# A change to a kernel

A Trainium2 kernel in raw Bass. Each change is traced through the code before it is run; then its result is given, and at the end why.

## The inputs

From the reference program:

~~~python
kernel_name = 'mk_cond_resid_d2_seqx_r8_a7a738'
~~~

The reference program's inputs, by name, type and shape:

~~~text
x: float32 [32, 128, 128]
condB_tauraws: float32 [32]
cond_256: float32 [32, 32]
condB_bn2: float32 [32]
cond_1024: float32 [32, 128]
itok_Sx32_0_1023: int32 [128, 32]
condB_uprev: float32 [32]
mask_SxS_bk0: bool [128, 128]
mask_Sx32_bk1: bool [128, 32]
L0_cond_tau_ctx: float32 []
L0_cond_Wg: float32 [128, 256]
L0_cond_bg: float32 [128]
L0_cond_Wn1: float32 [32, 128]
L0_cond_bn1: float32 [32]
L0_cond_Wsoma: float32 [128, 128]
L0_cond_bsoma: float32 [128]
L0_cond_Wtemp: float32 [128, 128]
L0_cond_btemp: float32 [128]
L0_cond_Wout: float32 [128, 128]
L0_cond_gamma: float32 [128]
L0_cond_beta: float32 [128]
L1_cond_Wq: float32 [128, 128]
L1_cond_bq: float32 [128]
L1_cond_Wk: float32 [128, 128]
L1_cond_bk: float32 [128]
L1_cond_Wv: float32 [128, 128]
L1_cond_bv: float32 [128]
L1_cond_Wo: float32 [128, 128]
L1_cond_bo: float32 [128]
~~~

## The kernel

This version passes the check below. Parts that the changes do not touch are left out, as marked.

~~~python
from contextlib import ExitStack
import numpy as np
import concourse.bass as bass
from concourse import mybir
F32 = mybir.dt.float32
BF16 = mybir.dt.bfloat16
I32 = mybir.dt.int32
U8 = mybir.dt.uint8
ALU = mybir.AluOpType
ACT = mybir.ActivationFunctionType
AX_X = mybir.AxisListType.X
P = 128
B = 32
GB = 4
G = B // GB
W = GB * P
D = 32
Q = 8
NCH = P // Q
NJ = NCH * D // P
H = 16
DH = P // H
K_SPARSE = 32
TERMS_Q = (0, 1, 0, 2, 1, 0)
TERMS_K = (0, 0, 1, 0, 1, 2)
NT = len(TERMS_Q)
KR = NT * DH
SLOT = 64
NU = H // 2
NZ = H // 4
BIG = 1.0e30
NT_RING = 8
SHIFTED_BY_POOL = (0, 1, 3)
SCALE = float(1.0 / np.sqrt(np.float32(DH)))
WCOLS = ["wg_x", "wg_ctx", "wsoma", "wtemp", "wout", "wq", "wk", "wv", "wo"]
COLS = ["bg", "bsoma", "btemp", "bq", "bk", "bmod", "bn1", "tau4"]
C_WN1 = len(COLS)
C_BLEND = C_WN1 + D
C_COLS = C_BLEND + D
R_TAU = 4 * P
R_U = R_TAU + D + 1
R_END = R_U + B
C_LT, C_LTM = 0, P
C_A = 2 * P
C_AM = C_A + NCH * D
C_P = C_AM + NCH * D
C_PM = C_P + D
# ... lines 48 to 54 stand in the diff
             "dense_lam", "cnt_one", "cnt_none"]
ACT_STEPS = ["exp_tau", "softplus", "lt", "exp_blend", "decay_p", "apow", "decay_a", "exp_u", "w_b3", "w_a1", "w_a3"]
def vec(name):
    return VEC_STEPS.index(name) + 1
def scal(name):
    return ACT_STEPS.index(name) + 1
def build(nc, x, w, wn2, cols, rows, consts, ident_in, idx, masks, out):
    with ExitStack() as ctx:
        def sb(name, shape, dt=F32):
            return ctx.enter_context(nc.sbuf_tensor(name, shape, dt))
        def sem(name):
            return ctx.enter_context(nc.semaphore(name))
        ident_sb = sb("ident_sb", [P, P])
# ... lines 68 to 74 stand in the diff
        bl = cols_sb[:, C_BLEND:C_BLEND + D]
        rows_sb = sb("rows_sb", [P, R_END])
        gamma, beta, bo, bv = [rows_sb[:, k * P:k * P + P] for k in range(4)]
        lt = sb("lt", [P, P])
        decay_a = sb("decay_a", [P, NCH, D])
        decay_p = sb("decay_p", [P, D])
        half_bw = sb("half_bw", [P, P])
        lag_a = sb("lag_a", [P, Q, P], BF16)
        lag_b = sb("lag_b", [P, Q, P], BF16)
        mod_pa = [sb(f"mod_pa{u}", [P, W], BF16) for u in range(2)]
        mod_pb = [sb(f"mod_pb{u}", [P, W], BF16) for u in range(2)]
        neg_lc = sb("neg_lc", [P, P])
        not_prior = sb("not_prior", [P, P])
        count_none = sb("count_none", [P, P])
        cnt1 = sb("count_min1", [P, P])
        lncnt = sb("lncnt", [P, P])
        use_b = sb("use_b", [P, B])
        dense_lam = sb("dense_lam", [P, B])
        hb = sb("hb", [P, 5])
        idx_i = sb("idx_i", [P, K_SPARSE], I32)
        masks_sb = sb("masks_sb", [P, P + K_SPARSE], U8)
        idx_m = sb("idx_m", [P, K_SPARSE])
        ident_b = sb("ident_b", [P, P], BF16)
        key_no = sb("key_no", [P, P])
        table_probe = sb("table_probe", [P, 1])
        lam, not_use = sb("lam", [P, B])[:], sb("not_use", [P, B])[:]
        idx_f, im_f = sb("idx_f", [P, K_SPARSE])[:], sb("im_f", [P, K_SPARSE])[:]
        x1b_all = sb("x1b_all", [P, B, P])
        v_all = sb("v_all", [P, B, P])
        q_parts = sb("q_parts", [P, 3, B * P], BF16)
        k_parts = sb("k_parts", [P, 3, B * P], BF16)
        stats = sb("stats", [P, 2, GB, 6])
        moments = sb("moments", [P, 2, GB, 2])
        vareps = sb("vareps", [P, 2, GB])
        rstd = sb("rstd", [P, 2, GB])
        minus_half = sb("minus_half", [P, GB])
        neg_max = sb("neg_max", [P, 2, H])
        rden = sb("rden", [P, 2, H])
        ARENA = 47 * W
        arena = sb("arena", [P, ARENA])
        at = [0]
        def take(n):
            at[0] += n
            assert at[0] <= ARENA, at[0]
            return arena[:, at[0] - n:at[0]]
        xT, th, ctxT, thd, bh = [], [], [], [], []
        somaT, h1T, modT, gT, gn, modn, mod_a, prod = [], [], [], [], [], [], [], []
        for u in range(2):
            four = take(4 * W)
            bh.append(four.rearrange("p (j n) -> p j n", j=NJ))
            xT.append(four[:, 0:W])
            th.append(four[:, W:2 * W])
            ctxT.append(four[:, 2 * W:3 * W])
            thd.append(four[:, 3 * W:4 * W])
# ... lines 129 to 135 stand in the diff
            prod.append([take(W), take(W)])
            modn.append(take(P))
# ... lines 138 to 144 stand in the diff
        one_hot = arena[:, at[0]:at[0] + K_SPARSE * P // 2].bitcast(BF16).rearrange("p (j k) -> p j k", k=P)
        x1T = take(W)
        qk_f = [take(W), take(W)]
        rest = take(W)
        crn, temporalT, tg, sg, ln = gn, [p[1] for p in prod], modT, gT, acc
        mod_rest = [p[0] for p in prod]
        vx = [take(H * D).rearrange("p (h e) -> p h e", h=H) for _ in range(2)]
        nbias = [take(P) for _ in range(2)]
        dtmp = take(P)
        attn = [take(P) for _ in range(2)]
        attnT = [take(P) for _ in range(2)]
        at[0] = 0
        def take_stack():
            return [take(NU * W // 2).bitcast(BF16).rearrange("p (n t) -> p n t", n=NU) for _ in range(2)]
        stack = [take_stack()]
        prob = [take(W) for _ in range(4)]
        probT = [take(W) for _ in range(4)]
        neg_t = [take(W) for _ in range(NT_RING)]
        yout = [take(W).rearrange("p (b c) -> p b c", b=GB) for _ in range(2)]
        oT = [take(W) for _ in range(2)]
        stack.append(take_stack())
        assert at[0] <= last_at
        c_sb = mod_a[1][:, 0:C_END]
        assert C_END <= 4 * W
        pr = bh[1].rearrange("p j n -> p (j n)")
        nt = D + 2
        sp_a, sp_b, sp_c, sp_d, lna = [pr[:, 64 * k:64 * k + nt] for k in range(5)]
        bl_e, bl_m, bl_s, bl_r, bl_4 = pr[:, 320:352], pr[:, 352:353], pr[:, 353:354], pr[:, 354:355], pr[:, 384:512]
        exp_lt, exp_p, apow = pr[:, 640:768], pr[:, 768:800], pr[:, 800:808]
        arg_a = pr[:, 1024:1536]
        exp_a = pr[:, 1536:2048]
        tau34 = sb("tau34", [P, nt])
        weights = arena[:, weights_at:weights_at + 2 * Q * P]
        w_lag = weights[:, 0:Q * P].rearrange("p (q c) -> p q c", q=Q)
        w_rest = weights[:, Q * P:2 * Q * P].rearrange("p (q c) -> p q c", q=Q)
        w_mid = sb("w_mid", [P, Q, P], BF16)
        ps = [ctx.enter_context(nc.psum_tensor(f"ps{u}", [P, 4, W], F32)) for u in range(2)]
# ... lines 182 to 188 stand in the diff
            "cross_ps cross_ready crossT_ps temporal_ready temp_ps temp_tanh mixed_ready out_ps aggr_begun "
            "stats_ready moments_ready vareps_ready rstd_ready centred xb_ready x1_ready x1b_ready "
            "x1T_ps x1T_ready q_ps k_ps v_ps qk_f_ready part1_ready rest1_ready part2_ready part3_ready v_stored "
            "counts_ps table_loaded stack_loaded0 stack_loaded1 logits_begun score_ps negt_ready shifted prob_ready probT_ps "
            "probT_ready pv_ps oT_ready on_ps rden_ready attn_ready attnT_ps attnT_ready y_ps y_ready "
            "y_stored0 y_stored1 lncnt_ready neg_lc_ready v_copied bias_a bias_ready vx_zeroed ")
        s = {n: sem(n) for n in names.split()}
        block = ctx.enter_context(nc.Block())
        def at_start(i, m, before):
            return isinstance(i, int) and 2 * i + m < before
        def grp(i, m, k=1, c=0):
            return i * (2 * k) + (m * k + c)
        def group_cols(i, m):
            return bass.ds(i * (2 * W) + m * W, W)
        def group_rows(i, m):
            return bass.ds(i * (2 * GB) + m * GB, GB)
        def by_row(ap):
            return ap.rearrange("p (b c) -> p b c", b=GB)
        def each_row(ap):
            return ap.unsqueeze(1).broadcast_to([P, GB, P])
        def pipeline(eng, front, step, end):
            front(0, 0)
            for m in range(3):
                step(0, m)
            with eng.Fori(1, G // 2 - 1) as i:
                step(i, 1)
                step(i, 2)
            end()
        x_v = x.rearrange("b t c -> t b c")
        out_v = out.rearrange("b t c -> t b c")
        LAST = G // 2 - 1
        NB2 = 2 * GB
        PEELED = 4
        def row_no(i, n):
            return NB2 * i + n if isinstance(i, int) else PEELED
        def over_rows(eng, step):
            for n in range(PEELED):
                step(0, n)
            with eng.Fori(0, B // NB2 - 1) as i:
                for n in range(PEELED, PEELED + NB2):
                    step(i, n)
            for n in range(PEELED, NB2):
                step(B // NB2 - 1, n)
        EXPS = [1 if z in SHIFTED_BY_POOL else 4 for z in range(NZ)]
        def exps_of(i, c):
            return i * (sum(EXPS) * NB2) + (sum(EXPS) * (c // NZ) + sum(EXPS[:c % NZ]))
        def shifts_of(i, c):
            n = len(SHIFTED_BY_POOL)
            return i * (n * NB2) + (n * (c // NZ) + sum(z in SHIFTED_BY_POOL for z in range(c % NZ)))
        @block.sync
# ... lines 239 to 246 stand in the diff
            for u in range(2):
                sp.sem_inc(s[f"y_stored{u}"], 16)
            def load_x(i, m):
                sp.wait_ge(s["ctx_ps"], grp(i, m, 1, -1))
                sp.wait_ge(s["xb_ready"], grp(i, m, 1, -1))
                sp.dma_start(by_row(xn[m % 2]), x_v[:, group_rows(i, m), :]).then_inc(s[f"x_loaded{m % 2}"], 16)
            with sp.Fori(0, G // 2 - 1) as i:
                for m in (2, 3):
                    load_x(i, m)
            def load_stack(i, u):
                for which, (parts, terms) in enumerate(((q_parts, TERMS_Q), (k_parts, TERMS_K))):
                    for n, part in enumerate(terms):
                        for slot in range(2):
                            r0 = slot * SLOT + n * DH
                            dst = stack[u][which][r0:r0 + DH, :, :]
                            src = parts[slot * SLOT:(slot + 1) * SLOT, part, group_cols(i, u)]
                            sp.dma_start(dst, src).then_inc(s[f"stack_loaded{u}"], 16)
            def store(i, u):
                sp.wait_ge(s["y_ready"], i * NB2 + GB * (u + 1))
                sp.dma_start(out_v[:, group_rows(i, u), :], yout[u]).then_inc(s[f"y_stored{u}"], 16)
            sp.wait_ge(s["cross_ps"], G - 1)
            load_stack(0, 0)
            sp.wait_ge(s["out_ps"], G)
            sp.wait_ge(s["ctx_ps"], G)
            sp.wait_ge(s["xb_ready"], G)
            sp.wait_ge(s["x1b_ready"], G)
            load_stack(0, 1)
            sp.wait_ge(s["part3_ready"], 2 * G)
            with sp.Fori(0, G // 2 - 1) as i:
                for u in range(2):
                    sp.wait_ge(s["score_ps"], i * (NZ * NB2) + NZ * GB * (u + 1))
                    load_stack(i + 1, u)
                    store(i, u)
            for u in range(2):
                store(G // 2 - 1, u)
            sp.wait_ge(s["y_stored0"], 16 + 16 * G // 2)
            sp.wait_ge(s["y_stored1"], 16 + 16 * G // 2)
        @block.tensor
        def _(pe):
            pe.wait_ge(s["small_loaded"], 48)
            def four(out_bank, lhs, rhs, done):
                for b in range(GB):
                    cs = slice(b * P, b * P + P)
                    mm = pe.matmul(out_bank[:, cs], lhs(cs), rhs(cs), start=True, stop=True)
                mm.then_inc(s[done], 1)
            def turned(out_bank, src, done):
                for b in range(GB):
                    cs = slice(b * P, b * P + P)
                    mm = pe.transpose(out_bank[:, cs], src[:, cs], ident)
                mm.then_inc(s[done], 1)
            def f_x(i, m):
                u = m % 2
                pe.wait_ge(s[f"x_loaded{u}"], i * 16 + 16 * (m // 2 + 1))
                if not at_start(i, m, 2):
                    pe.wait_ge(s["temporal_ready"], grp(i, m, 1, -1))
                turned(bank(u, 0), xn[u], "xT_ps")
            def f_context(i, m):
                u = m % 2
                if at_start(i, m, 1):
                    pe.wait_ge(s["vec_step"], vec("lt"))
                four(bank(u, 1), lambda cs: xn[u][:, cs], lambda cs: lt[:], "ctx_ps")
# ... lines 308 to 314 stand in the diff
                u = m % 2
                pe.matmul(bank(u, 2), wt["wg_x"], xT[u], start=True, stop=False)
                pe.wait_ge(s["ctx_ready"], grp(i, m, 1, 1))
                pe.matmul(bank(u, 2), wt["wg_ctx"], ctxT[u], start=False, stop=True).then_inc(s["wg_ps"], 1)
            def f_hidden(i, m):
# ... lines 320 to 330 stand in the diff
                pe.sem_inc(s["modn_begun"], 1)
                for b in range(GB):
                    mm = pe.transpose(bank(u, 1)[:, b * D:b * D + D], modT[u][0:D, b * P:b * P + P], ident[0:D, 0:D])
                mm.then_inc(s["modn_ps"], 1)
            def f_gated(i, m):
                u = m % 2
                pe.wait_ge(s["gated_ready"], grp(i, m, 1, 1))
                turned(bank(u, 2), gT[u], "gn_ps")
            def f_lags(i, m, lags):
                u = m % 2
                for lag in lags:
                    if lag == 0:
                        pe.wait_ge(s["soma_ready"], grp(i, m, 1, 1))
                        pe.wait_ge(s["mod_part3"], grp(i, m, 1, 1))
                        pe.wait_ge(s["mod_part1b"], grp(i, m, 1, 1))
                        if at_start(i, m, 1):
                            pe.wait_ge(s["vec_step"], vec("w_b2"))
                            pe.wait_ge(s["act_step"], scal("w_a3"))
                    if lag == 1:
                        pe.wait_ge(s["modn_ready"], grp(i, m, 1, 1))
                    if lag >= 2:
                        pe.wait_ge(s["prod_ready"], grp(i, m, Q, lag - 1))
                    pe.matmul(bank(u, lag % 2), lag_a[:, lag, :], mod_pa[u][:], start=True, stop=False)
                    pe.matmul(bank(u, lag % 2), lag_b[:, lag, :], mod_pb[u][:], start=False, stop=True)\
                        .then_inc(s["lag_ps"], 1)
            def b_states(i, m, blocks):
                u = m % 2
                for j in blocks:
                    if j == 0:
                        pe.wait_ge(s["gn_ready"], grp(i, m, 1, 1))
                    if j == 0 and not at_start(i, m, 2):
                        pe.wait_ge(s["v_stored"], grp(i, m, 1, -1))
                        pe.wait_ge(s["qk_f_ready"], grp(i, m, 2, -2))
                    if j == 1 and at_start(i, m, 2) and not at_start(i, m, 1):
                        pe.wait_ge(s["vec_step"], vec("cnt_none"))
                    if j >= 2:
                        pe.wait_ge(s["bh_ready"], grp(i, m, NJ, j - 1))
                    for b in range(GB):
                        if j == 0:
                            pe.wait_ge(s["mod_a_ready"], grp(i, m, GB, b + 1))
                        cs = slice(b * P, b * P + P)
                        mm = pe.matmul(bank(u, 2 + j % 2)[:, cs], mod_a[u][:, b * W + j * P:b * W + j * P + P],
                                       gn[u][:, cs], start=True, stop=True)
                    mm.then_inc(s["state_ps"], 1)
            def b_cross(i, m):
# ... lines 376 to 378 left out
                for j in range(NJ):
                    mm = pe.matmul(bank(u, 0)[32 * j:32 * j + 32, :], decay_p[:], bh[u][:, j, :],
                                   start=True, stop=True)
                mm.then_inc(s["cross_ps"], 1)
# ... lines 383 to 390 left out
            def b_out(i, m):
                u = m % 2
                if at_start(i, m, 1):
                    pe.wait_ge(s["vec_step"], vec("w_out"))
                pe.wait_ge(s["mixed_ready"], grp(i, m, 1, 1))
                four(bank(u, 3), lambda cs: sg[u][:, cs], lambda cs: wt["wout"], "out_ps")
            def c_x1T(i, m):
# ... lines 398 to 400 left out
                pe.wait_ge(s["centred"], grp(i, m, GB, GB))
# ... lines 402 to 414 left out
            def c_v(i, m):
                u = m % 2
                pe.wait_ge(s["qk_f_ready"], grp(i, m, 2, 1))
                four(bank(u, 2), lambda cs: x1T[:, cs], lambda cs: wt["wv"], "v_ps")
            def front(i, m):
                f_x(i, m)
                f_soma(i, m)
                pe.wait_ge(s["vec_step"], vec("blend_4"))
                pe.transpose(bank(1, 0)[:, 0:P], bl_4, ident).then_inc(s["blend_turned"], 1)
# ... lines 424 to 430 left out
            def step(i, m):
# ... lines 432 to 439 left out
                if not at_start(i, m, 1):
# ... lines 441 to 444 left out
                if not at_start(i, m, 1):
                    c_q(i, m - 1)
                b_crossT(i, m)
                if not at_start(i, m, 1):
# ... lines 449 to 452 left out
                if not at_start(i, m, 1):
# ... lines 454 to 457 left out
                if at_start(i, m, 1):
                    pe.wait_ge(s["vec_step"], vec(f"hot{K_SPARSE - 1}"))
                    for j in range(K_SPARSE):
                        mm = pe.matmul(bank(1, 3)[:, 0:P], ident_b[:], one_hot[:, j, :],
                                       start=(j == 0), stop=(j == K_SPARSE - 1))
                    mm.then_inc(s["counts_ps"], 1)
# ... lines 464 to 477 left out
            def scores(i, n, z):
                u, b = n // GB % 2, n % GB
# ... lines 480 to 488 left out
                for k in range(4):
                    r0, tile = SLOT * (z % 2), 4 * (z // 2) + k
                    mm = pe.matmul(ps[0][:, c % 2, k * P:k * P + P],
                                   stack[u][0][r0:r0 + KR, tile, b * P:b * P + P],
                                   stack[u][1][r0:r0 + KR, tile, b * P:b * P + P], start=True, stop=True)
                mm.then_inc(s["score_ps"], 1)
            def turn(i, n, z):
# ... lines 496 to 502 left out
                for k in range(4):
                    mm = pe.transpose(ps[0][:, 2 + c % 2, k * P:k * P + P], prob[c % 4][:, k * P:k * P + P], ident)
                mm.then_inc(s["probT_ps"], 1)
            def values(i, n, z):
# ... lines 507 to 514 left out
                for k in range(4):
                    mm = pe.matmul(ps[1][32 * k:32 * k + 32, n % 2, z * P:z * P + P], vx[n % 2][:, 4 * z + k, :],
                                   probT[c % 4][:, k * P:k * P + P], start=True, stop=True)
                mm.then_inc(s["pv_ps"], 1)
            def turn_o(i, n):
# ... lines 520 to 524 left out
                for z in range(NZ):
                    mm = pe.transpose(ps[1][:, 2, z * P:z * P + P], oT[n % 2][:, z * P:z * P + P], ident)
                mm.then_inc(s["on_ps"], 1)
# ... lines 528 to 560 left out
            for z in (NZ - 2, NZ - 1):
                values(i, NB2 - 1, z)
            turn_attn(i, NB2 - 2)
            project(i, NB2 - 2)
            turn_o(i, NB2 - 1)
            turn_attn(i, NB2 - 1)
            project(i, NB2 - 1)
        @block.scalar
        def _(act):
            act.wait_ge(s["x1b_ready"], 1)
            act.activation(table_probe[:], minus_half[:, 0:1], ACT.Exp).then_inc(s["table_loaded"], 1)
            act.wait_ge(s["small_loaded"], 48)
            act.wait_ge(s["vec_step"], vec("neg_abs_tau"))
            act.activation(sp_b, sp_a, ACT.Exp).then_inc(s["act_step"], 1)
            act.wait_ge(s["act_step"], scal("exp_tau"))
            act.activation(sp_c, sp_b, ACT.Ln, bias=1.0).then_inc(s["act_step"], 1)
            def f_x(i, m):
                u = m % 2
                act.wait_ge(s["xT_ps"], grp(i, m, 1, 1))
                act.activation(xT[u], bank(u, 0), ACT.Copy).then_inc(s["xT_ready"], 1)
            def f_context(i, m):
                u = m % 2
                act.wait_ge(s["ctx_ps"], grp(i, m, 1, 1))
                act.activation(ctxT[u], bank(u, 1), ACT.Copy).then_inc(s["ctx_ready"], 1)
            def f_dense(i, m):
                u = m % 2
                act.wait_ge(s["soma_ps"], grp(i, m, 1, 1))
                act.activation(somaT[u], bank(u, 0), ACT.Gelu, bias=col["bsoma"]).then_inc(s["soma_ready"], 1)
                if at_start(i, m, 1):
                    act.wait_ge(s["vec_step"], vec("mod_bias"))
# ... lines 591 to 597 stand in the diff
                act.wait_ge(s["modT_ps"], grp(i, m, 1, 1))
                act.activation(thd[u], bank(u, 1), ACT.Tanh, bias=hb[:, 2:3], scale=0.5).then_inc(s["modT_tanh"], 1)
            def f_modulation_n(i, m):
                u = m % 2
                act.wait_ge(s["modn_ps"], grp(i, m, 1, 1))
                act.activation(modn[u], bank(u, 1)[:, 0:P], ACT.Copy).then_inc(s["modn_ready"], 1)
                act.wait_ge(s["modT_ready"], grp(i, m, 1, 1))
                act.activation(mod_pb[u][64:96, :], modT[u][64:96, :], ACT.Copy).then_inc(s["mod_part1b"], 1)
            def f_gated(i, m):
                u = m % 2
                act.wait_ge(s["gn_ps"], grp(i, m, 1, 1))
                act.activation(gn[u], bank(u, 2), ACT.Copy).then_inc(s["gn_ready"], 1)
            def b_cross(i, m):
                u = m % 2
                act.wait_ge(s["cross_ps"], grp(i, m, 1, 1))
                act.activation(crn[u], bank(u, 0), ACT.Copy).then_inc(s["cross_ready"], 1)
            def b_gate(i, m):
                u = m % 2
                act.wait_ge(s["temp_ps"], grp(i, m, 1, 1))
                act.activation(tg[u], bank(u, 2), ACT.Tanh, bias=hb[:, 1:2], scale=0.5).then_inc(s["temp_tanh"], 1)
            def c_x1T(i, m):
                u = m % 2
                act.wait_ge(s["x1T_ps"], grp(i, m, 1, 1))
                if at_start(i, m, 1):
                    act.wait_ge(s["counts_ps"], 1)
                else:
                    act.wait_ge(s["v_ps"], grp(i, m, 1, 0))
                act.activation(x1T, bank(u, 3), ACT.Copy).then_inc(s["x1T_ready"], 1)
            def c_qk(i, m):
                u = m % 2
                for n, (done, args) in enumerate((("q_ps", dict(bias=hb[:, 3:4], scale=-SCALE)),
                                                  ("k_ps", dict(bias=hb[:, 4:5])))):
                    if not at_start(i, m, 1):
# ... lines 631 to 636 left out
            def front(i, m):
                f_x(i, m)
                act.wait_ge(s["const_loaded"], 16)
                act.wait_ge(s["vec_step"], vec("log_decay"))
                act.activation(exp_lt, c_sb[:, C_LT:C_LT + P], ACT.Exp, scale=lna[:, D + 1:D + 2])\
                    .then_inc(s["act_step"], 1)
                act.wait_ge(s["vec_step"], vec("blend_negmax"))
                act.activation(bl_e, bl, ACT.Exp, bias=bl_m).then_inc(s["act_step"], 1)
                act.activation(exp_p, c_sb[:, C_P:C_P + D], ACT.Exp, scale=lna[:, D:D + 1]).then_inc(s["act_step"], 1)
                act.activation(apow, c_sb[:, C_T:C_T + Q], ACT.Exp, scale=lna[:, D:D + 1]).then_inc(s["act_step"], 1)
                act.wait_ge(s["vec_step"], vec("decay_arg"))
                act.activation(exp_a, arg_a, ACT.Exp).then_inc(s["act_step"], 1)
                act.activation(lam, rows_sb[:, R_U:R_U + B], ACT.Exp, scale=-5.0).then_inc(s["act_step"], 1)
# ... lines 650 to 652 left out
                act.wait_ge(s["vec_step"], vec("w_lag"))
                act.activation(lag_b[96:128], w_lag[96:128], ACT.Copy).then_inc(s["act_step"], 1)
                act.wait_ge(s["vec_step"], vec("w_rest"))
                for r0 in (32, 96):
                    act.activation(lag_a[r0:r0 + 32], w_rest[r0:r0 + 32], ACT.Copy).then_inc(s["act_step"], 1)
                f_modulation_n(i, m)
                f_gated(i, m)
            def step(i, m):
# ... lines 661 to 664 left out
                if not at_start(i, m, 1):
# ... lines 666 to 669 left out
                if not at_start(i, m, 1):
                    c_qk(i, m - 1)
                b_gate(i, m)
                if at_start(i, m, 2) and m == 1:
                    act.wait_ge(s["vec_step"], vec("cnt_one"))
# ... lines 675 to 683 left out
            def exps(i, n, z):
# ... lines 685 to 693 left out
                for k in range(4):
                    act.wait_ge(s["negt_ready"], i * (4 * NZ * NB2) + (4 * c + k + 1))
                    act.activation(prob[c % 4][:, k * P:k * P + P], neg_t[c % NT_RING][:, k * P:k * P + P], ACT.Exp,
                                   bias=neg_max[:, n % 2, 4 * z + k:4 * z + k + 1], scale=-1.0)\
# ... lines 698 to 702 left out
                    act.wait_ge(s["pv_ps"], i * (NZ * NB2) + (c - 3))
                act.activation(probT[c % 4], ps[0][:, 2 + c % 2, :], ACT.Copy).then_inc(s["probT_ready"], 1)
            def move_attn(i, n):
                act.wait_ge(s["attnT_ps"], i * NB2 + (n + 1))
                act.activation(attnT[n % 2], ps[1][:, 3, 0:P], ACT.Copy).then_inc(s["attnT_ready"], 1)
            closing = {(0, 3): c_x1T, (1, 0): c_qk}
            def row_step(i, n):
                for z in range(NZ):
                    if (row_no(i, n), z) in closing:
                        closing[row_no(i, n), z](LAST, 1)
                    move(i, n, z)
                    if z == 2 and row_no(i, n) >= 2:
                        move_attn(i, n - 2)
                    row, quad = n + (z + 3) // NZ, (z + 3) % NZ
                    if row_no(i, row) < B:
                        exps(i, row, quad)
            pipeline(act, front, step, end)
            over_rows(act, row_step)
            move_attn(B // NB2 - 1, NB2 - 2)
            move_attn(B // NB2 - 1, NB2 - 1)
        @block.vector
        def _(dve):
            count = [0]
            def pro(name, ins, waited=True):
                count[0] += 1
                assert VEC_STEPS[count[0] - 1] == name, name
                ins.then_inc(s["vec_step"], 1)
                if waited:
                    dve.wait_ge(s["vec_step"], count[0])
# ... lines 732 to 748 stand in the diff
            pro("lt", dve.tensor_tensor(lt[:], exp_lt, c_sb[:, C_LTM:C_LTM + P], ALU.mult))
            pro("blend_max", dve.tensor_reduce(bl_s, bl, AX_X, ALU.max))
            pro("blend_negmax", dve.tensor_scalar(bl_m, bl_s, -1.0, None, ALU.mult))
            pro("decay_arg", dve.tensor_tensor(arg_a.rearrange("p (k d) -> p k d", d=D),
                                               c_sb[:, C_A:C_A + NCH * D].rearrange("p (k d) -> p k d", d=D),
                                               lna[:, 0:D].unsqueeze(1).broadcast_to([P, NCH, D]), ALU.mult))
            dve.wait_ge(s["act_step"], scal("exp_blend"))
            pro("blend_sum", dve.tensor_reduce(bl_s, bl_e, AX_X, ALU.add))
            pro("blend_recip", dve.reciprocal(bl_r, bl_s))
            pro("blend_4", dve.tensor_scalar(bl_4.rearrange("p (k d) -> p k d", d=D),
                                             bl_e.unsqueeze(1).broadcast_to([P, 4, D]), bl_r, 0.5,
                                             ALU.mult, ALU.mult))
            dve.wait_ge(s["blend_turned"], 1)
            pro("half_bw", dve.tensor_copy(half_bw[:], bank(1, 0)[:, 0:P]))
            dve.wait_ge(s["act_step"], scal("decay_a"))
            pro("decay_p", dve.tensor_tensor(decay_p[:], exp_p, c_sb[:, C_PM:C_PM + D], ALU.mult))
            pro("decay_a", dve.tensor_tensor(decay_a[:].rearrange("p k d -> p (k d)"), exp_a,
                                             c_sb[:, C_AM:C_AM + NCH * D], ALU.mult))
            pro("w_lag", dve.tensor_tensor(w_lag, half_bw[:].unsqueeze(1).broadcast_to([P, Q, P]),
                                           apow.unsqueeze(2).broadcast_to([P, Q, P]), ALU.mult))
            pro("w_a", dve.tensor_copy(lag_a[:], w_lag))
            pro("w_rest", dve.tensor_tensor(w_rest, w_lag, lag_a[:], ALU.subtract))
            pro("w_mid", dve.tensor_copy(w_mid[64:96], w_rest[64:96]))
            pro("w_b2", dve.tensor_tensor(lag_b[64:96], w_rest[64:96], w_mid[64:96], ALU.subtract))
            pro("key_no", dve.tensor_copy(key_no[:], c_sb[:, C_K:C_K + P]))
            pro("w_out", dve.tensor_scalar(wt["wout"], wt["wout"], 0.5, None, ALU.mult))
            def neighbours():
                dve.wait_ge(s["idx_loaded"], 32)
                pro("ident_b", dve.tensor_copy(ident_b[:], ident))
                pro("idx_f", dve.tensor_copy(idx_f, idx_i[:]))
                pro("mask_f", dve.tensor_copy(im_f, masks_sb[:, P:P + K_SPARSE]))
                pro("idx_plus", dve.scalar_tensor_tensor(idx_m[:], idx_f, 1.0, im_f, ALU.add, ALU.mult))
                pro("idx_masked", dve.tensor_scalar(idx_m[:], idx_m[:], -1.0, None, ALU.add))
            def one_hots(first, last):
                for j in range(first, last):
                    pro(f"hot{j}", dve.tensor_scalar(one_hot[:, j, :], key_no[:], idx_m[:, j:j + 1],
                                                     None, ALU.is_equal), waited=False)
            def late_tables():
                pro("not_prior", dve.tensor_scalar(not_prior[:], masks_sb[:, 0:P], -1.0, 1.0, ALU.mult, ALU.add),
                    waited=False)
                dve.wait_ge(s["act_step"], scal("exp_u"))
                pro("lam", dve.tensor_scalar(lam, lam, 10.0, None, ALU.mult))
                pro("use", dve.tensor_scalar(use_b[:], lam, 1.0, None, ALU.is_ge))
                pro("not_use", dve.tensor_scalar(not_use, use_b[:], -1.0, 1.0, ALU.mult, ALU.add))
                pro("dense_lam", dve.tensor_tensor(dense_lam[:], not_use, lam, ALU.mult))
                dve.wait_ge(s["counts_ps"], 1)
                pro("cnt_one", dve.tensor_scalar(cnt1[:], bank(1, 3)[:, 0:P], 1.0, None, ALU.max), waited=False)
                pro("cnt_none", dve.tensor_scalar(count_none[:], bank(1, 3)[:, 0:P], 0.0, BIG,
# ... lines 797 to 799 left out
            def packed(ap, lag):
                return ap[:, 0:(W // Q) * (Q - lag)].rearrange("p (n q) -> p n q", q=Q - lag)
            def f_gated(i, m):
# ... lines 803 to 805 left out
                dve.scalar_tensor_tensor(gT[u], th[u], 1.0, xT[u], ALU.add, ALU.mult).then_inc(s["gated_ready"], 1)
# ... lines 807 to 819 left out
            def f_lags(i, m, lags):
                u = m % 2
                for lag in lags:
                    dve.wait_ge(s["lag_ps"], grp(i, m, Q, lag + 1))
                    if lag == 0:
                        if not at_start(i, m, 2):
# ... lines 826 to 832 left out
            def b_states(i, m, blocks):
                u = m % 2
                for j in blocks:
                    dve.wait_ge(s["state_ps"], grp(i, m, NJ, j + 1))
                    dve.tensor_tensor(by_row(bh[u][:, j, :]), by_row(bank(u, 2 + j % 2)), each_row(half_bw[:]),
# ... lines 838 to 848 left out
            def c_moments(i, m):
                u = m % 2
                dve.wait_ge(s["out_ps"], grp(i, m, 1, 1))
                for b in range(GB):
                    dve.bn_stats(stats[:, u, b, :], bank(u, 3)[:, b * P:b * P + P]).then_inc(s["stats_ready"], 1)
                dve.wait_ge(s["stats_ready"], grp(i, m, GB, GB))
                dve.sem_inc(s["aggr_begun"], 1)
                for b in range(GB):
                    dve.bn_aggr(moments[:, u, b, :], stats[:, u, b, :]).then_inc(s["moments_ready"], 1)
                dve.wait_ge(s["moments_ready"], grp(i, m, GB, GB))
                dve.tensor_scalar(vareps[:, u, :], moments[:, u, :, 1], 1e-5, None, ALU.add)\
                    .then_inc(s["vareps_ready"], 1)
            def c_centre(i, m):
                u = m % 2
                for b in range(GB):
                    cs = slice(b * P, b * P + P)
                    dve.scalar_tensor_tensor(ln[u][:, cs], bank(u, 3)[:, cs], moments[:, u, b, 0:1], gamma,
                                             ALU.subtract, ALU.mult).then_inc(s["centred"], 1)
            def c_residual(i, m):
# ... lines 868 to 870 left out
                dve.wait_ge(s["centred"], grp(i, m, GB, GB))
                if not at_start(i, m, 2):
                    dve.wait_ge(s["x1b_ready"], grp(i, m, 1, 0))
                for b in range(GB):
                    cs = slice(b * P, b * P + P)
                    ins = dve.scalar_tensor_tensor(x1g[u][:, cs], ln[u][:, cs], rstd[:, u, b:b + 1], xb[u][:, cs],
                                                   ALU.mult, ALU.add)
                ins.then_inc(s["x1_ready"], 1)
            def c_rest(i, m, n):
                dve.wait_ge(s["part1_ready"], grp(i, m, 2, n + 1))
                if not (n == 0 and at_start(i, m, 1)):
# ... lines 882 to 896 left out
            def c_values(i, m):
                u = m % 2
                dve.wait_ge(s["v_ps"], grp(i, m, 1, 1))
                dve.tensor_tensor(v_all[:, group_rows(i, m), :], by_row(bank(u, 2)), each_row(bv), ALU.add)\
                    .then_inc(s["v_stored"], 1)
            def front(i, m):
# ... lines 903 to 905 left out
                dve.wait_ge(s["act_step"], scal("w_a3"))
            def step(i, m):
                closes, counts = not at_start(i, m, 1), at_start(i, m, 1)
# ... lines 909 to 923 left out
                if not at_start(i, m, 2):
# ... lines 925 to 928 left out
                if not at_start(i, m, 2):
# ... lines 930 to 933 left out
                if not at_start(i, m, 2):
# ... lines 935 to 955 left out
                if at_start(i, m, 2) and m == 1:
# ... lines 957 to 972 left out
            def logits(i, n, z):
# ... lines 974 to 982 left out
                for k in range(4):
                    cs = slice(k * P, k * P + P)
# ... lines 985 to 999 left out
            def result(i, n):
# ... lines 1001 to 1003 left out
                u, b = n // GB % 2, n % GB
# ... lines 1005 to 1034 left out
        def _(pool):
# ... lines 1036 to 1043 left out
            pool.wait_ge(s["small_loaded"], 48)
            def f_inputs(i, m):
                u = m % 2
                if not at_start(i, m, 2):
                    pool.wait_ge(s["x1_ready"], grp(i, m, 1, -1))
                pool.wait_ge(s[f"x_loaded{u}"], i * 16 + 16 * (m // 2 + 1))
                pool.tensor_tensor(by_row(xb[u]), by_row(xn[u]), each_row(beta), ALU.add).then_inc(s["xb_ready"], 1)
            def f_decayed(i, m, rows_):
                u = m % 2
                pool.wait_ge(s["modn_ready"], grp(i, m, 1, 1))
                for b in rows_:
                    pool.tensor_tensor(mod_a[u][:, b * W:b * W + W].rearrange("p (k d) -> p k d", d=D), decay_a[:],
                                       modn[u][:, b * D:b * D + D].unsqueeze(1).broadcast_to([P, NCH, D]),
                                       ALU.mult).then_inc(s["mod_a_ready"], 1)
            def f_lags(i, m, lags):
                u = m % 2
                for lag in lags:
# ... lines 1061 to 1064 left out
                    pr_ = prod[u][lag % 2][:, 0:(W // Q) * (Q - lag)].rearrange("p (n q) -> p n q", q=Q - lag)
# ... lines 1066 to 1070 left out
            def c_keep(i, m):
                u = m % 2
                pool.wait_ge(s["x1_ready"], grp(i, m, 1, 1))
                pool.tensor_tensor(x1b_all[:, group_rows(i, m), :], by_row(x1g[u]), each_row(bo), ALU.add)\
                    .then_inc(s["x1b_ready"], 1)
            def f_accumulate(i, m):
                f_decayed(i, m, range(0, 3))
                f_lags(i, m, range(1, 5))
                f_decayed(i, m, range(3, GB))
# ... lines 1080 to 1083 left out
            def step(i, m):
                f_inputs(i, m + 1)
                if not at_start(i, m, 1):
# ... lines 1087 to 1089 left out
                if at_start(i, m, 3) and m == 2:
# ... lines 1091 to 1143 left out
_ORDER = ["x", "w", "wn2", "cols", "rows", "consts", "ident", "idx", "masks"]
def shape_constants():
    c = np.zeros((P, C_END), np.float32)
    r = np.arange(P)
    lag = r[None, :] - r[:, None]
    c[:, C_LT:C_LT + P] = np.maximum(lag, 0)
    c[:, C_LTM:C_LTM + P] = lag >= 0
    to_start = np.repeat(np.arange(NCH) * Q, D)[None, :] - r[:, None]
    c[:, C_A:C_A + NCH * D] = np.maximum(to_start, 0)
    c[:, C_AM:C_AM + NCH * D] = to_start > 0
    inside = np.arange(D)[None, :] - (r // D * Q)[:, None]
    c[:, C_P:C_P + D] = np.clip(inside, 0, Q)
    c[:, C_PM:C_PM + D] = (inside >= 0) & (inside < Q)
    c[:, C_T:C_T + Q] = np.arange(Q)[None, :]
    c[:, C_K:C_K + P] = r[None, :]
    return c
def kernel(x, condB_tauraws, cond_256, condB_bn2, cond_1024, itok_Sx32_0_1023, condB_uprev, mask_SxS_bk0,
           mask_Sx32_bk1, L0_cond_tau_ctx, L0_cond_Wg, L0_cond_bg, L0_cond_Wn1, L0_cond_bn1, L0_cond_Wsoma,
           L0_cond_bsoma, L0_cond_Wtemp, L0_cond_btemp, L0_cond_Wout, L0_cond_gamma, L0_cond_beta, L1_cond_Wq,
           L1_cond_bq, L1_cond_Wk, L1_cond_bk, L1_cond_Wv, L1_cond_bv, L1_cond_Wo, L1_cond_bo):
    import concourse.bacc as bacc
    from concourse.bass_utils import run_bass_kernel_spmd
    def arr(a):
        return np.asarray(a)
    order = np.arange(P).reshape(NZ // 2, 2, 4, DH).transpose(1, 3, 0, 2).reshape(P)
    wg = arr(L0_cond_Wg).T
    weights = [wg[0:P], wg[P:2 * P], arr(L0_cond_Wsoma).T, arr(L0_cond_Wtemp).T, arr(L0_cond_Wout).T,
               arr(L1_cond_Wq)[order].T, arr(L1_cond_Wk)[order].T, arr(L1_cond_Wv).T, arr(L1_cond_Wo).T]
    taus = arr(condB_tauraws)
    four = P // D
    bn2 = np.tile(arr(condB_bn2), four)
    columns = {"bg": L0_cond_bg, "bsoma": L0_cond_bsoma, "btemp": L0_cond_btemp, "bq": arr(L1_cond_bq)[order],
               "bk": arr(L1_cond_bk)[order], "bmod": bn2, "bn1": np.tile(arr(L0_cond_bn1), four),
               "tau4": np.tile(taus, four)}
# ... lines 1178 to 1184 stand in the diff
                                arr(L0_cond_tau_ctx).reshape(1), arr(condB_uprev)])[None, :],
        "consts": shape_constants(),
        "ident": np.eye(P, dtype=np.float32),
        "idx": arr(itok_Sx32_0_1023),
        "masks": np.concatenate([arr(mask_SxS_bk0), arr(mask_Sx32_bk1)], axis=1),
    }
    nc = bacc.Bacc("TRN2", target_bir_lowering=False, num_devices=1)
    ins, args = {}, []
    for name in _ORDER:
        a = np.ascontiguousarray(arrays[name])
        ins[f"in_{name}"] = a
        args.append(nc.dram_tensor(f"in_{name}", a.shape, mybir.dt.from_np(a.dtype), kind="ExternalInput").ap())
    out = nc.dram_tensor("out", (B, P, P), F32, kind="ExternalOutput").ap()
    build(nc, *args, out)
    return run_bass_kernel_spmd(nc, [ins], core_ids=[0]).results[0]["out"]
~~~

## The check

Each version is built for the chip and then run in the instruction-level simulator with its race detector on. The run must end, and the outputs must be finite and agree with the reference within bounds. A version can fail by a data race, a semaphore race, a deadlock, NaN or inf, wrong values, a read of memory that it has not written, or a refusal by the build. The simulator fills memory that was never written with NaN and refuses most reads of bytes that still belong to an earlier tile.

## Change 1, to the kernel above

~~~diff
--- before.py
+++ after.py
@@ -48,7 +48,7 @@
 C_T = C_PM + D
 C_K = C_T + Q
 C_END = C_K + P
-VEC_STEPS = ["neg_abs_tau", "neg_relu_tau", "gate_biases", "mod_bias", "q_bias", "k_bias", "log_decay", "lt",
+VEC_STEPS = ["neg_abs_tau", "neg_relu_tau", "gate_biases", "mod_bias", "q_bias", "k_bias"] + [f"wn2_row{b}" for b in range(GB)] + ["log_decay", "lt",
              "blend_max", "blend_negmax", "decay_arg", "blend_sum", "blend_recip", "blend_4", "half_bw", "decay_p",
              "decay_a", "w_lag", "w_a", "w_rest", "w_mid", "w_b2", "key_no", "w_out", "ident_b", "idx_f",
              "mask_f", "idx_plus", "idx_masked"] + [f"hot{j}" for j in range(K_SPARSE)] + ["not_prior", "lam", "use", "not_use",
@@ -68,7 +68,8 @@
         ident = ident_sb[:]
         w_sb = sb("w_sb", [P, len(WCOLS), P])
         wt = {n: w_sb[:, k, :] for k, n in enumerate(WCOLS)}
-        wn2_sb = sb("wn2_sb", [D, P])
+        wn2_sb = sb("wn2_sb", [P, P])
+        wn2_row = sb("wn2_row", [P, GB, P])
         cols_sb = sb("cols_sb", [P, C_COLS])
         col = {n: cols_sb[:, k:k + 1] for k, n in enumerate(COLS)}
         wn1 = cols_sb[:, C_WN1:C_WN1 + D]
@@ -129,7 +130,7 @@
             mod_a.append(take(4 * W))
         for u in range(2):
             somaT.append(take(W))
-            h1T.append(take(W))
+            h1T.append(take(P))
             modT.append(take(W))
             gT.append(take(W))
             gn.append(take(W))
@@ -138,7 +139,7 @@
             weights_at = at[0] - 5 * W - P
         xn = [take(W) for _ in range(2)]
         xb, acc, x1g = [[take(W)] for _ in range(3)]
-        take(W // 2)
+        take(2 * W)
         last_at = at[0]
         for bufs in (xb, acc, x1g):
             bufs.append(take(W))
@@ -182,7 +183,7 @@
         def bank(u, k):
             return ps[u][:, k, :]
         names = (
-            "small_loaded const_loaded x_loaded0 x_loaded1 w_loaded idx_loaded vec_step act_step blend_turned "
+            "small_loaded wn2_loaded const_loaded x_loaded0 x_loaded1 w_loaded idx_loaded vec_step act_step blend_turned "
             "half_set xT_ps xT_ready ctx_ps ctx_ready wg_ps h1_ps soma_ps gate_tanh h1_ready soma_ready modT_ps "
             "modn_begun modn_ps modT_tanh gated_ready modT_ready modn_ready mod_part1 mod_rest_ready mod_part2 "
             "mod_part3 mod_part1b mod_a_ready gn_ps gn_ready lag_ps prod_ready lag_added state_ps bh_ready "
@@ -239,8 +240,9 @@
         def _(sp):
             for dst, src, done in ((rows_sb[:], rows.broadcast_to([P, R_END]), "small_loaded"),
                                    (cols_sb[:], cols, "small_loaded"), (ident, ident_in, "small_loaded"),
-                                   (by_row(xn[0]), x_v[:, 0:GB, :], "x_loaded0"), (c_sb, consts, "const_loaded"),
-                                   (w_sb[:], w, "w_loaded"), (wn2_sb[:], wn2, "w_loaded"),
+                                   (by_row(xn[0]), x_v[:, 0:GB, :], "x_loaded0"), (wn2_sb[:], wn2, "wn2_loaded"),
+                                   (c_sb, consts, "const_loaded"),
+                                   (w_sb[:], w, "w_loaded"),
                                    (by_row(xn[1]), x_v[:, GB:2 * GB, :], "x_loaded1"),
                                    (idx_i[:], idx, "idx_loaded"), (masks_sb[:], masks, "idx_loaded")):
                 sp.dma_start(dst, src).then_inc(s[done], 16)
@@ -308,7 +310,7 @@
             def f_soma(i, m):
                 u = m % 2
                 if at_start(i, m, 1):
-                    pe.wait_ge(s["w_loaded"], 32)
+                    pe.wait_ge(s["w_loaded"], 16)
                 pe.wait_ge(s["xT_ready"], grp(i, m, 1, 1))
                 pe.matmul(bank(u, 0), wt["wsoma"], xT[u], start=True, stop=True).then_inc(s["soma_ps"], 1)
             def f_gate(i, m):
@@ -320,11 +322,18 @@
                 u = m % 2
                 if not at_start(i, m, 2):
                     pe.wait_ge(s["centred"], grp(i, m, GB, -GB))
-                pe.matmul(bank(u, 3)[0:D, :], wn1, xT[u], start=True, stop=True).then_inc(s["h1_ps"], 1)
+                for b in range(GB):
+                    mm = pe.matmul(bank(u, 3)[b * D:b * D + D, 0:P], wn1, xT[u][:, b * P:b * P + P],
+                                   start=True, stop=True)
+                mm.then_inc(s["h1_ps"], 1)
             def f_modulation(i, m):
                 u = m % 2
                 pe.wait_ge(s["h1_ready"], grp(i, m, 1, 1))
-                pe.matmul(bank(u, 1), wn2_sb[:], h1T[u][0:D, :], start=True, stop=True).then_inc(s["modT_ps"], 1)
+                if at_start(i, m, 1):
+                    pe.wait_ge(s["vec_step"], vec(f"wn2_row{GB - 1}"))
+                for b in range(GB):
+                    mm = pe.matmul(bank(u, 1)[:, b * P:b * P + P], wn2_row[:, b, :], h1T[u], start=True, stop=True)
+                mm.then_inc(s["modT_ps"], 1)
             def f_modulation_n(i, m):
                 u = m % 2
                 pe.wait_ge(s["modT_ready"], grp(i, m, 1, 1))
@@ -591,7 +600,7 @@
                 act.wait_ge(s["wg_ps"], grp(i, m, 1, 1))
                 act.activation(th[u], bank(u, 2), ACT.Tanh, bias=hb[:, 0:1], scale=0.5).then_inc(s["gate_tanh"], 1)
                 act.wait_ge(s["h1_ps"], grp(i, m, 1, 1))
-                act.activation(h1T[u][0:D, :], bank(u, 3)[0:D, :], ACT.Gelu, bias=col["bn1"][0:D, :])\
+                act.activation(h1T[u], bank(u, 3)[:, 0:P], ACT.Gelu, bias=col["bn1"])\
                     .then_inc(s["h1_ready"], 1)
             def f_modulation(i, m):
                 u = m % 2
@@ -732,17 +741,22 @@
             for n in range(2):
                 dve.memset(mod_pb[n][0:64, :], 0.0).then_inc(s["half_set"], 1)
             dve.memset(lag_b[0:64], 0.0).then_inc(s["half_set"], 1)
+            dve.memset(wn2_row[:], 0.0).then_inc(s["half_set"], 1)
             dve.wait_ge(s["small_loaded"], 48)
             dve.tensor_copy(tau34[:, 0:D], rows_sb[:, R_TAU:R_TAU + D]).then_inc(s["half_set"], 1)
             dve.tensor_copy(tau34[:, D:D + 1], col["tau4"]).then_inc(s["half_set"], 1)
             dve.tensor_copy(tau34[:, D + 1:D + 2], rows_sb[:, R_TAU + D:R_TAU + D + 1]).then_inc(s["half_set"], 1)
-            dve.wait_ge(s["half_set"], 6)
+            dve.wait_ge(s["half_set"], 7)
             pro("neg_abs_tau", dve.scalar_tensor_tensor(sp_a, tau34[:], -1.0, tau34[:], ALU.mult, ALU.min))
             pro("neg_relu_tau", dve.tensor_scalar(sp_d, tau34[:], 0.0, -1.0, ALU.max, ALU.mult))
             pro("gate_biases", dve.tensor_scalar(hb[:, 0:2], cols_sb[:, 0:3:2], 0.5, None, ALU.mult))
             pro("mod_bias", dve.tensor_scalar(hb[:, 2:3], col["bmod"], 0.5, None, ALU.mult))
             pro("q_bias", dve.tensor_scalar(hb[:, 3:4], col["bq"], -SCALE, None, ALU.mult))
             pro("k_bias", dve.tensor_copy(hb[:, 4:5], col["bk"]))
+            dve.wait_ge(s["wn2_loaded"], 16)
+            for b in range(GB):
+                rows_of = slice(b * D, b * D + D)
+                pro(f"wn2_row{b}", dve.tensor_copy(wn2_row[rows_of, b, :], wn2_sb[rows_of, :]), waited=b == GB - 1)
             dve.wait_ge(s["act_step"], scal("softplus"))
             pro("log_decay", dve.tensor_tensor(lna, sp_d, sp_c, ALU.subtract))
             dve.wait_ge(s["act_step"], scal("lt"))
@@ -1178,7 +1192,7 @@
     arrays = {
         "x": arr(x),
         "w": np.stack(weights, axis=1),
-        "wn2": np.tile(arr(cond_256).T, (1, four)),
+        "wn2": np.tile(arr(cond_256).T, (four, four)),
         "cols": np.concatenate([np.stack([arr(columns[n]) for n in COLS], axis=1), arr(L0_cond_Wn1).T,
                                 arr(cond_1024).T], axis=1),
         "rows": np.concatenate([arr(L0_cond_gamma), arr(L0_cond_beta), arr(L1_cond_bo), arr(L1_cond_bv), taus,
~~~

### Trace

1. The diff, in order.
 - VEC_STEPS gains `wn2_row0..3` between `k_bias` and `log_decay`.
 - `wn2_sb` goes from [32,128] to [128,128]; `wn2_row` [128,4,128] is new.
 - `h1T` shrinks from `take(W)` to `take(P)`; the pad grows from `W // 2` to `2 * W`.
 - Semaphore `wn2_loaded` is new; the wn2 DMA signals it and moves ahead of the consts DMA.
 - `f_soma` waits `w_loaded` 16, not 32.
 - PE `f_hidden`: four matmuls into bank(u,3), quadrant b, columns 0:128. `f_modulation`: four matmuls into bank(u,1), with K=128.
 - ACT writes `h1T[u]` from bank(u,3)[:, 0:P] with the full `bn1` column.
 - DVE: one more memset, `half_set` 7, four copies into `wn2_row`.
 - Host: wn2 tiled (4,4).

2. Arena, in units of W=512 floats. Two `four` blocks take 8 and two mod_a take 8, giving 16. Per u after the change: somaT 1, h1T 0.25, modT, gT, gn 3, prod 2, modn 0.25 = 6.5, so 29. xn brings 31, xb/acc/x1g 34, the pad 36 = `last_at`. Before: 16+14.5+2+3+0.5 = 36. Everything after `last_at` keeps its address, and the end is 36+3+4+2+0.5+0.25+0.5+0.5 = 46.75, under 47. The second layout needs 8+4+4+8+2+2+8 = 36, so `assert at[0] <= last_at` holds with equality.

3. Does `weights_at = at[0] - 5 * W - P` still hit the right place? Back from the end of u=1: modn 0.25, prod 2, gn, gT, modT = 5.25, so it is the start of modT[1], at 23.75. Its 4W reach 27.75, the end of prod[1][0]. The h1T size does not enter. `xn` starts at 29, clear of it. `one_hot` stays at 39 to 43.

4. SBUF growth. `wn2_sb` costs 512 bytes per partition either way; `wn2_row` adds 2048. Arena 96256; x1b_all and v_all 32768; q_parts and k_parts 49152; w_sb 4608; rows_sb 2308; lag_a, lag_b, both mod_pa, both mod_pb 8192; w_mid and decay_a 4096; the remaining small tensors about 7.7 KB. Together that is about 205100, and 207150 with `wn2_row`. The Trainium skill's SBUF page gives about 208 KiB = 212992 usable. It fits by about 5.7 KiB.

5. Do moved phase-one buffers meet a phase-two write too early? stack[1] covers 28 to 36: now the tail of prod[1][1], modn[1], xn, xb0, acc0, x1g0, pad. Before it covered those in full and also the tail of gn[1]. The waits `out_ps` G, `ctx_ps` G, `xb_ready` G, `x1b_ready` G stand before `load_stack(0, 1)`, and the covered set only shrank.

6. The new pairs are neg_t[7] (23 to 24) with h1T[1] and the head of modT[1]; yout (24 to 26) with modT[1], gT[1] and the head of gn[1]; oT (26 to 28) with gn[1] and prod[1]. These are read as tg, sg, crn and temporalT of group 7. sg feeds `b_out`, which waits `mixed_ready`. neg_t follows `score_ps`, and oT follows `pv_ps`. MATMULs complete in program order by the skill's TensorE page, so scores issued after the last `b_out` place these writes after the reads. PE's `end` body is left out; the structure of `pipeline` puts it before the row phase. No break is visible.

7. The h1 arithmetic. For b=0..3 the output is partitions 32b to 32b+31, columns 0:128, lhsT wn1 [128,32], rhs xT columns 128b to 128b+127. Start partitions 0/32/64/96 are legal column tiles. `start=True` clears only bits of the bank in the written quadrant, and nothing accumulates there. All 128 partitions × 128 columns are written before ACT reads. `bn1` is tiled four times on the host, so quadrant b gets the right bias.

8. Can the wider partition span in bank(u,3) meet another engine? The other accesses printed there are full height: states j odd, out, the x1T copy, bn_stats, centring, counts at [:, 0:P], and in the row phase `turn` and `move` for odd c, and `move_attn`. Each already overlapped the old [0:32, 0:512] write, in quadrant 0, so it had to be ordered against it; the new footprint needs the same edges. The wait `centred` at `grp(i, m, GB, -GB)` stays: for group 2 it is 4, for group 7 it is 24. The new column range 0:128 lies within the old one, so counts on bank(1,3) gain no new neighbour.

9. Modulation. `wn2_row[:, b, :]` is wn2 in rows 32b to 32b+31 and zero elsewhere. Times h1T (finite on all 128 rows) it gives the product of block b only, into columns 128b to 128b+127. The four slices fill bank(u,1), and ACT reads it after `modT_ps`, incremented by the fourth matmul. `modT_ps` and `h1_ps` still rise by one per group. The source slice `wn2_sb[32b:32b+32]` holds cond_256.T tiled four times across, as the (4,4) tile provides.

10. Who writes `wn2_row` before PE reads? The memset increments `half_set`. The contributions are 2 mod_pb, 1 lag_b, 1 wn2_row, 3 tau copies = 7, equal to the new wait, so zeroing has completed before the copies. The DMA gives `wn2_loaded` 16 and DVE waits for 16. Copies are vec_step 7 to 10; only the last is waited, at 10. The DVE queue is strict FIFO. PE waits `vec("wn2_row3")` = 10 in group 0; later groups follow on the same queue. Copy operands start in the same quadrant.

11. Does the name list match the call order? After `k_bias` (6) come rows 7 to 10, then `log_decay` 11; the assert passes. ACT waits use `vec(...)`, so they move along. Can DVE block? Its new wait is fed by the fourth-to-fifth SP DMA, which waits for nothing later. No cycle.

12. `w_loaded` now tops out at 16. The printed wait is 16. DVE's `w_out` scaling is covered through `blend_turned`: PE raises that after `f_soma`, hence after `w_loaded`. Another wait for 32 in a line left out would hang; none is printed.

13. h1T reuse: ACT writes h1T[u] of group g+2 after `h1_ps`, which PE issues after the group g modulation matmuls. Ordered by PE's program order.

14. Forecast: the riskiest new access is PE's K=128 read of `wn2_row`, with its zero blocks. `half_set` 7, `wn2_loaded` 16 and vec_step 10 close it. The relocated arena closes by the sums in steps 2, 3 and 5. What remains is unseen waits in omitted lines. A pass is expected.

Verdict before the run: it passes the check (chance of passing: 89 in 100).

### Result

The version passed the check.

## Why change 1 passed

A near version failed with a semaphore race:

~~~text
SemaphoreRace: Activation (I-2669) waits for semaphore $100 small_loaded >= 48, which can be met by SP (I-52) (incremented it to 16), SP (I-53) (incremented it to 32), SP (I-54) (incremented it to 48) and also by SP (I-53) (incremented it to 32), SP (I-54) (incremented it to 48), SP (I-56) (incremented it to 64): on hardware the wait may pass after either.
~~~

From that version to this one:

~~~diff
--- before.py
+++ after.py
@@ -184,5 +184,5 @@
             return ps[u][:, k, :]
         names = (
-            "small_loaded const_loaded x_loaded0 x_loaded1 w_loaded idx_loaded vec_step act_step blend_turned "
+            "small_loaded wn2_loaded const_loaded x_loaded0 x_loaded1 w_loaded idx_loaded vec_step act_step blend_turned "
             "half_set xT_ps xT_ready ctx_ps ctx_ready wg_ps h1_ps soma_ps gate_tanh h1_ready soma_ready modT_ps "
             "modn_begun modn_ps modT_tanh gated_ready modT_ready modn_ready mod_part1 mod_rest_ready mod_part2 "
@@ -241,5 +241,5 @@
             for dst, src, done in ((rows_sb[:], rows.broadcast_to([P, R_END]), "small_loaded"),
                                    (cols_sb[:], cols, "small_loaded"), (ident, ident_in, "small_loaded"),
-                                   (by_row(xn[0]), x_v[:, 0:GB, :], "x_loaded0"), (wn2_sb[:], wn2, "small_loaded"),
+                                   (by_row(xn[0]), x_v[:, 0:GB, :], "x_loaded0"), (wn2_sb[:], wn2, "wn2_loaded"),
                                    (c_sb, consts, "const_loaded"),
                                    (w_sb[:], w, "w_loaded"),
@@ -754,5 +754,5 @@
             pro("q_bias", dve.tensor_scalar(hb[:, 3:4], col["bq"], -SCALE, None, ALU.mult))
             pro("k_bias", dve.tensor_copy(hb[:, 4:5], col["bk"]))
-            dve.wait_ge(s["small_loaded"], 64)
+            dve.wait_ge(s["wn2_loaded"], 16)
             for b in range(GB):
                 rows_of = slice(b * D, b * D + D)
~~~

The easiest break was the completion count for the relocated `wn2` load. DVE needs `wn2_sb` before the `wn2_row` copies. PE, Activation, DVE and Pool all have a printed wait for `small_loaded` at 48, exactly the three loads of rows, columns and identity. In the passing version the load has its own semaphore: `(wn2_sb[:], wn2, "wn2_loaded")`, matched by `dve.wait_ge(s["wn2_loaded"], 16)`. So 48 and 16 can each be met in only one way.

The near version put a fourth load on `small_loaded`, for a total of 64, and left the waits for 48. Its message lists I-52, I-53, I-54, or I-53, I-54, I-56. The second set lacks I-52, likely the rows load, since it comes first in the list. Activation could then pass with one needed load missing. I-56 is likely `wn2_sb`, the fifth entry.

The deciding rule is in the message: a wait must not be satisfiable by different increments. The Trainium skill's DMA page gives the hardware reason: completion is not FIFO per issuing engine, and an intermediate count does not tell which bytes have landed. Around this, `half_set` reaches 7, PE waits for `vec(f"wn2_row{GB - 1}")`, and both arena layouts fit. Behaviour on a chip was not run.

The trace in hindsight. The forecast was right. Steps 10 and 12 decided it: `wn2_loaded` 16, `half_set` 7, vec_step 10 and `w_loaded` 16 all recount. Step 10 never named the danger of sharing `small_loaded`, which the near run shows. Step 11 is loose in "fourth-to-fifth SP DMA": `wn2_sb` is the fifth. Step 6's list of new pairs is wrong: it leaves out the u=0 buffers, which also moved (for example neg_t[1] with modT[0], and neg_t[6] with modn[0] and somaT[1]), and the pairs yout with modT[1] and oT with gn[1] existed before. Step 5 leaves out that stack[1] formerly covered prod[1][0] too; its conclusion that the covered set shrank holds. The arena figures (29, 36, 46.75 units) and the space left, about 5.7 KiB, recount correctly. Steps 5, 6, 8 and 12 leaned on left-out lines for phase order, bank(u,3) neighbours and further `w_loaded` waits. The pass settles those doubts for the simulator only.

To carry over. When a DMA load is moved or added, check, for every wait on its semaphore, that each increment the wait does not count is ordered after the wait or after the increments it counts. Where a wait stops below the new total and another load is ordered after neither, that load's completions can stand in for a missing one.
